# A change to a kernel

A Trainium2 kernel in Tile for eight cores. Each change is traced through the code before it is run; then its result is given, and at the end why.

## The inputs

From the reference program:

~~~python
kernel_name = 'mk_sandwich_d1_jaxref_r8_e17496'
~~~

The reference program's inputs, by name, type and shape, before any split over the cores:

~~~text
L0_attn_x: bfloat16 [8, 256, 128]
L0_attn_w_in: bfloat16 [384, 128]
L0_attn_b_in: bfloat16 [384]
L0_attn_w_out: bfloat16 [128, 128]
L0_attn_b_out: bfloat16 [128]
L0_ffn_centroid: bfloat16 [8, 128]
L0_ffn_Wg: bfloat16 [8, 128, 342]
L0_ffn_bg: bfloat16 [8, 342]
L0_ffn_W1: bfloat16 [8, 128, 342]
L0_ffn_b1: bfloat16 [8, 342]
L0_ffn_W2: bfloat16 [8, 342, 128]
L0_ffn_b2: bfloat16 [8, 128]
~~~

## The kernel

This version passes the check below.

~~~python
import concourse.bass as bass
from concourse import mybir
from concourse.kernels.custom_comms.operand import get_peer_info
from concourse.libnrt import PhysicalAddress, logical_to_physical_core_id
from concourse.masks import make_identity
F32 = mybir.dt.float32
BF16 = mybir.dt.bfloat16
ALU = mybir.AluOpType
ACT = mybir.ActivationFunctionType
B, L, D = 8, 256, 128
NE, H = 8, 342
CH = 125
NK = -(-NE * H // CH)
def chunk_rows(k):
    return min(CH, NE * H - CH * k)
def first_chunk(e):
    return H * e // CH
def last_chunk(e):
    return (H * (e + 1) - 1) // CH
def bias_chunk(e):
    return 3 * e if e < NE - 1 else NK - 2
EPS = 1e-5
FILL_B = 2
def input_shard_spec():
    return {"L0_attn_x": (("core_a", "core_b", "hbm"), None, None)}
def kernel(tc, ins, outs):
    nc = tc.nc
    out = outs[0]
    with (
        tc.sbuf_pool(name="const", bufs=1) as cp,
        tc.sbuf_pool(name="work", bufs=2) as wp,
        tc.psum_pool(name="pgu", bufs=5) as pgu,
        tc.psum_pool(name="py", bufs=1) as py,
    ):
        mine = [cp.tile([128, D], BF16, name=f"mine{j}") for j in range(2)]
        every = [nc.dram_tensor(f"every{j}", [B, 128, D], BF16, kind="Internal") for j in range(2)]
        with tc.manual_schedule():
            compute(tc, ins, cp, wp, pgu, py, mine)
        with tc.collective(replica_groups=[list(range(8))], shared_outs=[e[:] for e in every], sems=2) as coll:
            for arm in tc.SwitchCoreId([mybir.EngineType.Pool], n=128):
                rank = arm.logical % 8
                base = arm.logical - rank
                dst = core_at(base, arm)
                total = sum(lanes(core_at(base + r, arm), dst).bit_count() for r in range(8))
                for j in range(2):
                    coll.remote_dma(
                        every[j][rank], mine[j][:], remote_sem=coll.sems[j],
                        pid=dst.pnc, routing_id=dst.rid, dma_engine_mask=lanes(core_at(arm.logical, arm), dst),
                    )
                    if rank == 0:
                        coll.wait_inc(coll.sems[j], total, acquire=[every[j][:]])
        with tc.If(nc.sync.partition_id() == 0):
            for j in range(2):
                nc.sync.dma_start(out=out[:, 128 * j:128 * j + 128, :], in_=every[j][:])
def core_at(logical, arm):
    return PhysicalAddress.from_phys(logical_to_physical_core_id(logical, arm.node_id_4), arm.node_id_4)
def lanes(src, dst):
    return get_peer_info(src, dst).peer_dma_mask
def compute(tc, ins, cp, wp, pgu, py, mine):
    nc = tc.nc
    x_d = ins["L0_attn_x"]
    w_in, b_in = ins["L0_attn_w_in"], ins["L0_attn_b_in"]
    w_out, b_out = ins["L0_attn_w_out"], ins["L0_attn_b_out"]
    cen_d = ins["L0_ffn_centroid"]
    wg_d, bg_d = ins["L0_ffn_Wg"], ins["L0_ffn_bg"]
    w1_d, b1_d = ins["L0_ffn_W1"], ins["L0_ffn_b1"]
    w2_d, b2_d = ins["L0_ffn_W2"], ins["L0_ffn_b2"]
    V, S, P, G = nc.vector, nc.scalar, nc.tensor, nc.gpsimd
    RNG = range(2)
    def const(shape, dt, name):
        return cp.tile(shape, dt, name=name)
    x = const([128, 2, D], BF16, "x")
    wo = const([128, D], BF16, "wo")
    wv = const([128, D], BF16, "wv")
    bv = const([128, 1], BF16, "bv")
    bo = const([128, 1], BF16, "bo")
    wv_src = w_in[:, :].rearrange("(h s) i -> h s i", s=24)
    nc.sync.dma_start(out=wo[:], in_=w_out[:, :])
    nc.sync.dma_start(out=wv[:], in_=wv_src[:, 16:24, :])
    nc.sync.dma_start(out=x[:], in_=x_d[0].rearrange("(j p) d -> p j d", j=2))
    nc.sync.dma_start(out=bv[:], in_=b_in[:].rearrange("(h s) -> h s", s=24)[:, 16:24])
    nc.sync.dma_start(out=bo[:], in_=b_out[:].rearrange("(p o) -> p o", o=1))
    wg = const([128, NE, H], BF16, "wg")
    w1 = const([128, NE, H], BF16, "w1")
    w2 = const([CH + 1, NK, D], BF16, "w2")
    w2_flat = w2_d.rearrange("e h d -> (e h) d")
    full = [0, 6, 11, 16, NK - 1]
    shared = {}
    for e in range(1, NE):
        k, r = first_chunk(e), H * e - CH * first_chunk(e)
        shared[e, k] = (const([CH, D], BF16, f"wz{e}"), r, CH)
        if r <= 64:
            shared[e - 1, k] = (const([CH, D], BF16, f"wa{e}"), 0, r)
    def down_parts(e):
        for k in range(first_chunk(e), last_chunk(e) + 1):
            hi = min(chunk_rows(k), H * (e + 1) - CH * k)
            if (e, k) in shared:
                yield k, CH, shared[e, k][0][:]
            else:
                n = CH + 1 if k == bias_chunk(e) else hi
                yield k, n, w2[:n, k]
    idf = const([128, 128], F32, "idf")
    make_identity(nc, idf[:])
    cen = const([NE, D], BF16, "cen")
    bgn = const([NK - 1, CH], BF16, "bgn")
    b1n = const([NK - 1, CH], BF16, "b1n")
    PEB = 4
    npe = (NK - 1 - PEB) // 2 + 1
    brow = const([128, npe, CH], BF16, "brow")
    G.dma_start(out=cen[:], in_=cen_d[:, :])
    for t, src in ((bgn, bg_d), (b1n, b1_d)):
        G.dma_start(out=t[:], in_=src.rearrange("e h -> (e h)")[:CH * (NK - 1)].rearrange("(k p) -> k p", p=CH))
    G.dma_start(out=w2[CH:CH + 1, 0:NK - 3:3, :], in_=b2_d[:NE - 1, :].rearrange("(o e) d -> o e d", o=1))
    iota_i = const([128, NE], mybir.dt.int32, "iota_i")
    G.iota(iota_i[:], [[1, NE]], base=0, channel_multiplier=0)
    half = const([128, 4], F32, "half")
    G.memset(half[:], 0.5)
    nhalf = const([128, 1], F32, "nhalf")
    G.memset(nhalf[:], -0.5)
    quart = const([128, 128], F32, "quart")
    G.memset(quart[:], 0.25)
    iota_f = const([128, NE], F32, "iota_f")
    G.tensor_copy(iota_f[:], iota_i[:])
    junk = const([128, 512], BF16, "junk")
    V.memset(junk[:], 0.0)
    eps = const([128, 1], F32, "eps")
    V.memset(eps[:], EPS)
    ones = const([128, 256], BF16, "ones")
    V.memset(ones[:], 1.0)
    for t, lo, hi in shared.values():
        V.memset(t[:], 0.0)
    V.memset(brow[:, :3], 0.0)
    tail = const([chunk_rows(NK - 1), 2], BF16, "tail")
    for e in range(0, NE, 2):
        nc.sync.dma_start(out=wg[:, e:e + 2, :], in_=wg_d[e:e + 2].rearrange("e d h -> d e h"))
        nc.sync.dma_start(out=w1[:, e:e + 2, :], in_=w1_d[e:e + 2].rearrange("e d h -> d e h"))
        lo, hi = full[e // 2], full[e // 2 + 1]
        nc.sync.dma_start(out=w2[:CH, lo:hi], in_=w2_flat[CH * lo:CH * hi].rearrange("(k p) d -> p k d", p=CH))
        if e == 2:
            nc.sync.dma_start(out=w2[CH:CH + 1, NK - 2, :], in_=b2_d[NE - 1:, :])
            for i, src in enumerate((bg_d, b1_d)):
                nc.sync.dma_start(out=tail[:, i:i + 1], in_=src.rearrange("e h -> (e h)")[CH * (NK - 1):].rearrange("(p o) -> p o", o=1))
            nc.sync.dma_start(out=w2[:chunk_rows(NK - 1), NK - 1], in_=w2_flat[CH * (NK - 1):])
        if e > 0:
            for key in sorted(shared, key=lambda key: key[1]):
                if e - 3 < key[0] < e if e < NE - 2 else key[0] >= e - 2:
                    t, lo, hi = shared[key]
                    nc.sync.dma_start(out=t[lo:hi], in_=w2_flat[CH * key[1] + lo:CH * key[1] + hi])
    warm = const([128, 1], F32, "warm")
    S.activation(warm[:], eps[:], ACT.Sqrt)
    hb = [const([CH + 1, 2, D], BF16, f"hb{i}") for i in range(6)]
    hl = [[const([CH + (c == 0), D], BF16, f"hl{j}{c}") for c in range(2)] for j in RNG]
    cb = const([128, 128], BF16, "cb")
    V.tensor_scalar(cb[:], idf[:], 1.0 / D, None, ALU.subtract)
    idb = const([128, 128], BF16, "idb")
    V.tensor_copy(idb[:], idf[:])
    V.memset(brow[:, 3:], 0.0)
    bg_pe = bg_d.rearrange("e h -> (e h)")[CH * PEB:CH * (PEB + 2 * npe - 1)]
    G.dma_start(out=brow[0:1, 0:npe - 1], in_=bg_pe[:2 * CH * (npe - 1)].rearrange("(o k p) -> o k p", o=1, p=2 * CH)[:, :, :CH])
    G.dma_start(out=brow[0:1, npe - 1], in_=bg_pe[2 * CH * (npe - 1):].rearrange("(o p) -> o p", o=1))
    for t in (hb[0], hb[3], hl[0][0], hl[1][0]):
        G.memset(t[96:CH + 1], 1.0)
    def bank():
        return pgu.tile([128, 512], F32, name="gu")
    def ybank(name):
        return py.tile([128, 512], F32, name=name)
    pb, wps, pq, p1w, pz0, pz1 = [bank() for _ in range(5)] + [ybank("ya")]
    pw = p1w[:, :256]
    prt = [pz1[:, 256:264]]
    p1, pq, pb, pz0, pz1 = [t[:, :D] for t in (p1w, pq, pb, pz0, pz1)]
    pz = [pz0, pz1]
    def fill(n, cols):
        for _ in range(n):
            P.matmul(wps[:, :cols], junk[:, :128], junk[:, :cols], start=True, stop=True)
    fill(4, 512)
    P.matmul(p1, wo[:], cb[:], start=True, stop=True)
    fill(4, 128)
    p1h = const([128, D], BF16, "p1h")
    p1l = const([128, D], BF16, "p1l")
    S.copy(p1h[:], p1)
    wsum = const([128, 1], F32, "wsum")
    wjunk = const([128, D], F32, "wjunk")
    S.activation(wjunk[:], wv[:], ACT.Copy, accum_out=wsum[:])
    V.tensor_tensor(p1l[:], p1, p1h[:], ALU.subtract)
    pxt = ybank("yx")[:, :192].bitcast(BF16).rearrange("p (a d) -> p a d", d=D)
    xt = const([128, 2, D], BF16, "xt")
    xst = const([128, 2, 6], F32, "xst")
    mv1 = const([128, 2, 2], F32, "mv1")
    sd1 = const([128, 2], F32, "sd1")
    r1 = const([128, 2], F32, "r1")
    xc = const([128, 2, D], F32, "xc")
    mh = const([128, 1], BF16, "mh")
    ml = const([128, 1], BF16, "ml")
    P.matmul(pq, wv[:], p1h[:], start=True, stop=False)
    P.matmul(pq, wv[:], p1l[:], start=False, stop=False)
    for j in RNG:
        P.transpose(pxt[:, j, :], x[:, j, :], idb[:])
    V.tensor_scalar(mh[:], wsum[:], -1.0 / D, None, ALU.mult)
    V.scalar_tensor_tensor(ml[:], wsum[:], -1.0 / D, mh[:], ALU.mult, ALU.subtract)
    V.bn_stats(xst[:, 0, :], x[:, 0, :])
    V.tensor_copy(xt[:], pxt[:, 0:2, :])
    V.bn_stats(xst[:, 1, :], x[:, 1, :])
    for j in RNG:
        V.bn_aggr(mv1[:, j, :], xst[:, j, :])
    def bcast(col):
        return col[:, 0:1].to_broadcast([128, 128])
    P.matmul(pq, bcast(mh), p1h[:], start=False, stop=False)
    P.matmul(pq, bcast(mh), p1l[:], start=False, stop=False)
    P.matmul(pq, bcast(ml), p1h[:], start=False, stop=True)
    qh = const([128, D], BF16, "qh")
    ql = const([128, D], BF16, "ql")
    S.copy(qh[:], pq)
    S.activation(sd1[:], mv1[:, :, 1], ACT.Sqrt, bias=eps[:, 0:1])
    V.tensor_tensor(ql[:], pq, qh[:], ALU.subtract)
    V.tensor_scalar(xc[:, 0, :], x[:, 0, :], mv1[:, 0, 0:1], None, ALU.subtract)
    V.reciprocal(r1[:], sd1[:])
    V.tensor_scalar(xc[:, 1, :], x[:, 1, :], mv1[:, 1, 0:1], None, ALU.subtract)
    P.matmul(pb, bcast(bv), p1h[:], start=True, stop=False)
    P.matmul(pb, bcast(bv), p1l[:], start=False, stop=False)
    P.matmul(pb, bcast(bo), cb[:], start=False, stop=True)
    bc = const([128, D], F32, "bc")
    S.copy(bc[:], pb)
    for j in RNG:
        P.matmul(pz[j], xt[:, j, :], qh[:], start=True, stop=False)
    for j in RNG:
        P.matmul(pz[j], xt[:, j, :], ql[:], start=False, stop=True)
    y = const([128, 2, D], F32, "y")
    sq = const([128, 2, D], F32, "sq")
    v2 = const([128, 2], F32, "v2")
    e3 = const([128, 2], F32, "e3")
    sd2 = const([128, 2], F32, "sd2")
    r2 = const([128, 2], F32, "r2")
    x1 = const([128, 2, D], F32, "x1")
    w = const([128, 2, D], F32, "w")
    v3 = const([128, 2], F32, "v3")
    sd3 = const([128, 2], F32, "sd3")
    r3 = const([128, 2], F32, "r3")
    yx = const([128, 2, D], F32, "yx")
    c3 = const([128, 2], F32, "c3")
    u3 = const([128, 2], F32, "u3")
    xs = const([128, 2, D], BF16, "xs")
    xsT = const([128, 2, D], BF16, "xsT")
    wT = const([128, 2, D], F32, "wT")
    ct = const([128, NE], F32, "ct")
    csq = const([128, NE], F32, "csq")
    bp = const([CH, 2, NK], F32, "bp")
    rr = const([128, 2], F32, "rr")
    s2 = const([128, 2], F32, "s2")
    pc2 = pq[:, :NE]
    ybt = ybank("yb")
    pxs = ybt[:, :128].bitcast(BF16).rearrange("p (a d) -> p a d", d=D)
    prt.append(ybt[:, 256:264])
    pct = ybt[:, 128:128 + NE // 2].bitcast(BF16)
    c2 = const([128, NE], F32, "c2")
    P.transpose(pct, cen[:], idb[:NE, :NE])
    fill(12, 256)
    for k, bn in enumerate((bgn, b1n)):
        P.transpose(pxt[:CH, 2, NK * k:NK * k + NK - 1], bn[:], idb[:NK - 1, :NK - 1])
    for j in RNG:
        V.scalar_tensor_tensor(y[:, j, :], pz[j], r1[:, j:j + 1], bc[:], ALU.mult, ALU.add)
    for j in RNG:
        S.activation(sq[:, j, :], y[:, j, :], ACT.Square, scale=D ** -0.5, accum_out=v2[:, j:j + 1])
    S.activation(sd2[:], v2[:], ACT.Sqrt, bias=eps[:, 0:1])
    for j in RNG:
        V.scalar_tensor_tensor(yx[:, j, :], y[:, j, :], 2.0 / D, xc[:, j, :], ALU.mult, ALU.mult, accum_out=c3[:, j:j + 1])
    V.tensor_scalar(ct[:], pct, -2.0, None, ALU.mult)
    V.tensor_tensor(csq[:], ct[:], ct[:], ALU.mult)
    G.tensor_scalar(e3[:], v2[:], 1.0 + EPS, EPS * EPS, ALU.mult, ALU.add)
    for j in RNG:
        V.scalar_tensor_tensor(u3[:, j:j + 1], mv1[:, j, 1:2], sd2[:, j:j + 1], c3[:, j:j + 1], ALU.mult, ALU.add)
    for j in RNG:
        V.scalar_tensor_tensor(w[:, j, :], xc[:, j, :], sd2[:, j:j + 1], y[:, j, :], ALU.mult, ALU.add)
        S.activation(sd3[:, j:j + 1], u3[:, j:j + 1], ACT.Sqrt, bias=e3[:, j:j + 1], scale=sd2[:, j:j + 1])
    tl = const([128, 1], F32, "tl")
    S.activation(tl[:], sd3[:, 1:2], ACT.Silu)
    P.matmul(pc2, quart[:], csq[:], start=True, stop=True)
    fill(3, 256)
    G.tensor_tensor(v3[:], u3[:], sd2[:], ALU.mult)
    G.tensor_tensor(v3[:], v3[:], v2[:], ALU.add)
    G.tensor_scalar(v3[:], v3[:], float(D), None, ALU.mult)
    for j in RNG:
        P.transpose(pw[:, j * D:(j + 1) * D], w[:, j, :], idf[:])
    V.reciprocal(r3[:, 0:1], sd3[:, 0:1])
    V.tensor_copy(c2[:], pc2)
    V.reciprocal(r3[:, 1:2], sd3[:, 1:2])
    for j in RNG:
        V.tensor_scalar(xs[:, j, :], w[:, j, :], r3[:, j:j + 1], None, ALU.mult)
    G.tensor_tensor(rr[:], r3[:], r3[:], ALU.mult)
    G.tensor_tensor(s2[:], v3[:], rr[:], ALU.mult)
    V.tensor_copy(wT[:].rearrange("p a b -> p (a b)"), pw)
    for j in RNG:
        P.transpose(pxs[:, j, :], xs[:, j, :], idb[:])
        fill(FILL_B, 128)
    V.tensor_copy(xsT[:], pxs)
    V.tensor_copy(bp[:, :, :NK - 1], pxt[:CH, 2, :2 * NK].rearrange("p (k c) -> p k c", k=2)[:, :, :NK - 1])
    V.reciprocal(r2[:], sd2[:])
    xsTf = xsT[:].rearrange("p a b -> p (a b)")
    wgf = wg[:].rearrange("p e h -> p (e h)")
    w1f = w1[:].rearrange("p e h -> p (e h)")
    banks = {}
    def on_pe(k):
        return k >= PEB and (k - PEB) % 2 == 0
    def gate_up(k, between=None):
        n = chunk_rows(k)
        t = bank()
        g, u = t[:n, :256], (ybank("yx") if k == 0 else t)[:n, 256:]
        cols = slice(CH * k, CH * k + n)
        if between is not None:
            logits(between)
        if on_pe(k):
            P.matmul(g, brow[:, (k - PEB) // 2, :n], ones[:], start=True, stop=False)
        P.matmul(g, wgf[:, cols], xsTf, start=not on_pe(k), stop=True)
        P.matmul(u, w1f[:, cols], xsTf, start=True, stop=True)
        banks[k] = g, u
    def silu(k, name, cols=slice(0, 256)):
        g = banks[k][0][:, cols]
        s = wp.tile(list(g.shape), BF16, name=name)
        if on_pe(k):
            S.activation(s[:], g, ACT.Silu)
        else:
            S.activation(s[:], g, ACT.Silu, bias=bp[:chunk_rows(k), 0, k:k + 1])
        return s
    def glu(k, out, s, cols=slice(0, 256)):
        V.scalar_tensor_tensor(out, banks[k][1][:, cols], bp[:chunk_rows(k), 1, k:k + 1], s[:], ALU.add, ALU.mult)
    def down(e, ye, j, h):
        parts = list(down_parts(e))
        for i, (k, n, rhs) in enumerate(parts):
            P.matmul(ye, h(k, j)[:n], rhs, start=(i == 0), stop=(i == len(parts) - 1))
    we = const([128, 2, NE], F32, "we")
    acc = [const([128, D], F32, f"acc{j}") for j in RNG]
    def gather(e, ye, eng, js=RNG):
        for j in js:
            on_dve = e == NE - 1 or (e % 2 == 1 and j == 1) or (e == NE - 2 and j == 0)
            if on_dve != (eng is V):
                continue
            if on_dve:
                V.scalar_tensor_tensor(acc[j][:], ye[j], we[:, j, e:e + 1], acc[j][:], ALU.mult, ALU.add)
            elif e == 0:
                S.activation(acc[j][:], ye[j], ACT.Copy, scale=we[:, j, e:e + 1])
            else:
                t = wp.tile([128, D], F32, name=f"t{j}")
                S.activation(t[:], ye[j], ACT.Copy, scale=we[:, j, e:e + 1])
                G.tensor_tensor(acc[j][:], acc[j][:], t[:], ALU.add)
    S16 = [128, 2, NE]
    d2 = const(S16, F32, "d2")
    top = const([128, 2, 8], F32, "top")
    idx = const([128, 2, 8], mybir.dt.uint32, "idx")
    idxf = const([128, 2, 2], F32, "idxf")
    dist = const([128, 2, 2], F32, "dist")
    df = const([128, 2], F32, "df")
    th = const([128, 2], F32, "th")
    w0 = const([128, 2], F32, "w0")
    msk = const([128, 2, 2, NE], F32, "msk")
    def top2(j):
        V.max(top[:, j, :], d2[:, j, :])
        V.max_index(idx[:, j, :], top[:, j, :], d2[:, j, :])
    def logits(j):
        P.matmul(prt[j], wT[:, j, :], ct[:], start=True, stop=True)
        if j == 0:
            V.scalar_tensor_tensor(d2[:, 0, :], prt[0], r3[:, 0:1], c2[:], ALU.mult, ALU.add)
            top2(0)
    for k in range(5):
        gate_up(k, {0: 0, 2: 1}.get(k))
    def route(c):
        if c == 0:
            V.scalar_tensor_tensor(d2[:, 1, :], prt[1], r3[:, 1:2], c2[:], ALU.mult, ALU.add)
        elif c == 1:
            top2(1)
            G.tensor_tensor(dist[:], top[:, :, 0:2], s2[:].unsqueeze(2).to_broadcast([128, 2, 2]), ALU.add)
            G.tensor_scalar(dist[:], dist[:], 1e-12, None, ALU.max)
            G.tensor_tensor(dist[:], dist[:], half[:].rearrange("p (a b) -> p a b", a=2), ALU.pow)
            G.tensor_tensor(df[:], dist[:, :, 0], dist[:, :, 1], ALU.subtract)
        else:
            V.tensor_copy(idxf[:], idx[:, :, 0:2])
            for k in RNG:
                V.tensor_tensor(msk[:, k], iota_f[:].unsqueeze(1).to_broadcast(S16), idxf[:, :, k:k + 1].to_broadcast(S16), ALU.is_equal)
            G.tensor_tensor(msk[:, 0], msk[:, 0], msk[:, 1], ALU.subtract)
    ye = {}
    gather_at = {(0, 0): 9, (0, 1): 9, (1, 0): 10, (1, 1): 11, (2, 0): 12, (2, 1): 13, (3, 0): 14, (3, 1): 13,
                 (4, 0): 16, (4, 1): 17, (5, 0): 19, (5, 1): 19}
    down_at = {e: last_chunk(e) for e in range(NE - 1)}
    down_at[2], down_at[3] = 9, 11
    for k in range(NK - 2):
        s = silu(k, f"s{k % 3}")
        if k == 14:
            G.tensor_copy(bp[:chunk_rows(NK - 1), :, NK - 1], tail[:])
        if k == 7:
            S.activation(th[:], df[:], ACT.Tanh, scale=0.5)
            G.tensor_scalar(w0[:], th[:], 0.5, 0.5, ALU.mult, ALU.add)
            G.tensor_tensor(we[:], msk[:, 0], w0[:].unsqueeze(2).to_broadcast(S16), ALU.mult)
            G.tensor_tensor(we[:], we[:], msk[:, 1], ALU.add)
            for j in RNG:
                G.tensor_scalar(x1[:, j, :], w[:, j, :], r2[:, j:j + 1], mv1[:, j, 0:1], ALU.mult, ALU.add)
        glu(k, hb[k % 6][:chunk_rows(k)].rearrange("p a b -> p (a b)"), s)
        if k < 3:
            route(k)
        for (e, j), at in gather_at.items():
            if k == at:
                gather(e, ye[e], V, (j,))
                gather(e, ye[e], S, (j,))
        for e in range(NE - 1):
            if k == down_at[e]:
                ye[e] = [ybank("ya"), ybank("yb")] if e % 2 else [ybank("yx"), ybank("yb")] if e == NE - 2 else [ybank("yx")] * 2
                ye[e] = [ye[e][j][:, j * D:(j + 1) * D] for j in RNG]
                for j in RNG:
                    down(e, ye[e][j], j, lambda k, j: hb[k % 6][:, j, :])
        if k + 5 < NK:
            gate_up(k + 5)
    e = NE - 1
    yp, ye = ye[e - 1], [ybank("ya")[:, :D], None]
    fst = [const([128, 6], F32, f"fst{j}") for j in RNG]
    mv4 = [const([128, 2], F32, f"mv4{j}") for j in RNG]
    sd4 = [const([128, 1], F32, f"sd4{j}") for j in RNG]
    tl2 = const([128, 1], F32, "tl2")
    r4 = [const([128, 1], F32, f"r4{j}") for j in RNG]
    ac = [const([128, D], F32, f"ac{j}") for j in RNG]
    sl = {}
    for j in RNG:
        for k in (NK - 2, NK - 1):
            sl[j, k] = silu(k, f"sl{j}{k}", slice(j * D, (j + 1) * D))
    gather(e - 1, yp, S, (1,))
    S.activation(tl2[:], eps[:], ACT.Sqrt)
    def glu_last(j, k):
        glu(k, hl[j][k - NK + 2][:chunk_rows(k)], sl[j, k], slice(j * D, (j + 1) * D))
    def down_last(j):
        down(e, ye[j], j, lambda k, j: hl[j][k - NK + 2] if k > NK - 3 else hb[k % 6][:, j, :])
    glu_last(0, NK - 2)
    glu_last(0, NK - 1)
    down_last(0)
    glu_last(1, NK - 2)
    gather(e - 1, yp, V, (0,))
    glu_last(1, NK - 1)
    ye[1] = ybank("yx")[:, :D]
    down_last(1)
    gather(e, ye, V, (0,))
    V.bn_stats(fst[0][:], acc[0][:])
    gather(e, ye, V, (1,))
    V.bn_aggr(mv4[0][:], fst[0][:])
    S.activation(sd4[0][:], mv4[0][:, 1:2], ACT.Sqrt, bias=eps[:, 0:1])
    V.bn_stats(fst[1][:], acc[1][:])
    V.tensor_scalar(ac[0][:], acc[0][:], mv4[0][:, 0:1], None, ALU.subtract)
    V.bn_aggr(mv4[1][:], fst[1][:])
    S.activation(sd4[1][:], mv4[1][:, 1:2], ACT.Sqrt, bias=eps[:, 0:1])
    V.reciprocal(r4[0][:], sd4[0][:])
    V.scalar_tensor_tensor(mine[0][:], ac[0][:], r4[0][:], x1[:, 0, :], ALU.mult, ALU.add)
    V.tensor_scalar(ac[1][:], acc[1][:], mv4[1][:, 0:1], None, ALU.subtract)
    V.reciprocal(r4[1][:], sd4[1][:])
    V.scalar_tensor_tensor(mine[1][:], ac[1][:], r4[1][:], x1[:, 1, :], ALU.mult, ALU.add)
~~~

## The check

Each version is built for the chip and then run in the instruction-level simulator with its race detector on. The run must end, and the outputs must be finite and agree with the reference within bounds. A version can fail by a data race, a semaphore race, a deadlock, NaN or inf, wrong values, a read of memory that it has not written, or a refusal by the build. The simulator fills memory that was never written with NaN and refuses most reads of bytes that still belong to an earlier tile. Tile gives a tile its slot at its first write; tiles of one tag take their slots in the order in which the code first writes them, while other ready work may be reordered; a deadlock over slots is found when the kernel is built. The race detector takes semaphore waits and drains, with what follows from them, as order. Queue order serves between TensorE's matmuls and transposes, except in the row-tile case below; on another engine it does not order a compute instruction's write after an earlier compute instruction's read, whatever the distance. It also counts as data races, when nothing orders them, two engines on one PSUM bank and 32-partition quadrant, reads included; two matmuls from different row tiles of one tiling mode into one bank and quadrant; and two Pool instructions in which different Q7 cores both read or both write the same 16 partitions, the cores being counted from each operand's start partition. A wait on an engine's compute instruction covers its earlier compute instructions. Most reads of SBUF or PSUM bytes last written under another tensor's name are refused, padding included.

## Change 1, to the kernel above

~~~diff
--- before.py
+++ after.py
@@ -321,6 +321,9 @@
             S.activation(s[:], g, ACT.Silu, bias=bp[:chunk_rows(k), 0, k:k + 1])
         return s
     def glu(k, out, s, cols=slice(0, 256)):
+        if k in (5, 13):
+            G.tensor_tensor(out, banks[k][1][:, cols], s[:], ALU.mult)
+            return
         V.scalar_tensor_tensor(out, banks[k][1][:, cols], bp[:chunk_rows(k), 1, k:k + 1], s[:], ALU.add, ALU.mult)
     def down(e, ye, j, h):
         parts = list(down_parts(e))
~~~

### Trace

1. The diff has one hunk, inside `glu`. For `k in (5, 13)` it issues `G.tensor_tensor(out, banks[k][1][:, cols], s[:], ALU.mult)` and returns, so the `V.scalar_tensor_tensor` with the bias `bp[:, 1, k]` is skipped. It touches the up half of the bank held in `banks[k][1]`, the buffer `hb[k % 6]` and the tile `s`. No tag, shape or semaphore line changes.

2. Which calls reach the branch? The loop `for k in range(NK - 2)` calls `glu(k, hb[k % 6][:chunk_rows(k)]..., s)`. NE * H = 2736 and CH = 125, so NK = -(-2736 // 125) = 22 and the loop covers k = 0..19. Trip k = 0 takes the old path; k = 5 and k = 13 take the new one; k = 19 takes the old one. `glu_last` passes k = 20 and 21, which never match. Two Pool instructions are therefore added, both at build time through Python ints, so the branch is certainly traced.

3. Where does the second operand live? `gate_up(k)` does `t = bank()` and `g, u = t[:n, :256], (ybank("yx") if k == 0 else t)[:n, 256:]`, then `banks[k] = g, u`. `bank()` is `pgu.tile([128, 512], F32, name="gu")`, and `pgu` comes from `tc.psum_pool(name="pgu", bufs=5)`. For k = 5, `gate_up(5)` is issued at the end of trip 0, u is columns 256..511 of a 2 KiB PSUM bank, on partitions 0..124. For k = 13 it is the same, issued in trip 8. So in1 position `banks[k][1][:, cols]` is a PSUM access pattern in both cases, with cols = 0..255.

4. Is a PSUM operand legal on `G`? `G` is `nc.gpsimd`. The Trainium skill's PSUM page says that GpSimd has no PSUM read or write port and that any GpSimd op with a PSUM operand fails the back end's verifier ("GPSIMD Instructions cannot access PSUM"). The engine is named explicitly, so there is no choice of engine that could move the instruction elsewhere. Do the other Pool instructions in the kernel ever name PSUM? `G.tensor_tensor(acc[j][:], acc[j][:], t[:], ALU.add)` reads `acc` and `t` from SBUF pools, and the gather path first moves `ye[j]` out through `S.activation(t[:], ye[j], ...)`. `G.tensor_scalar(e3[:], v2[:], ...)`, the `dist`, `msk`, `we` and `x1` lines all use `cp` tiles. So the new line is the only Pool access to PSUM, and it is refused.

5. Are the other operands in order? `out` is `hb[5]` for k = 5 and `hb[1]` for k = 13, rows 0..124, as a 125 x 256 BF16 pattern in SBUF; `s` is a `wp` tile of shape [125, 256], BF16, written by `silu`. Shapes agree with u at 125 x 256. Those two operands raise nothing.

6. What would the values be if the instruction did run? The old line computes (u + b1) * s. The new one computes u * s, without b1 for 125 hidden units at k = 5 and again at k = 13. `gate_up` puts only the gate bias on the PE: `on_pe(k)` adds `brow`, loaded from `bg_d`, to g, and u gets a lone matmul with `start=True, stop=True`. Nothing else adds b1 for these chunks. Chunk 5 spans hidden rows 625..749 and chunk 13 spans 1625..1749, touching experts 1, 2, 4 and 5. The values would thus lack b1 if that bias is nonzero; its drawn values are not printed here. This comes only after a build that accepts the instruction.

7. Order and slots: Tile tracks the accesses of the new instructions like any other, with waits on the matmul for u, on `silu` for s, and on earlier readers of `hb[5]` and `hb[1]`. The write to `hb` now comes from Pool, and `down` waits for it by the same tracking. The release of the `gu` slot would follow the Pool read; no cycle arises, because that read depends only on earlier work.

8. Weighing: the PSUM operand on Pool is met on every schedule and before any simulation, because it is a property of the instruction itself. The missing bias in step 6 would be wrong values, but needs a build that passes. The forecast is a refusal by the build over an operand that the engine cannot reach.

Verdict before the run: the build refuses it (chance of passing: 2 in 100).

### Result

The version was refused by the build.

~~~text
ValueError: I-457 (InstTensorTensor): ins[0], tensor 'gu_409', is in PSUM, which the Pool engine (nc.gpsimd) cannot read or write, and the compiler refuses it. Issue this instruction on nc.vector or nc.scalar, or give it a tensor in SBUF
~~~

## Trying a fix

Step 4 found it: ins[0], 'gu_409', is the PSUM operand `banks[k][1][:, cols]`, which Pool cannot reach. Step 6 found the lost b1. A repair must let VectorE add the bias into an SBUF tile and leave the product on Pool.

~~~diff
--- before.py
+++ after.py
@@ -323,5 +323,7 @@
     def glu(k, out, s, cols=slice(0, 256)):
         if k in (5, 13):
-            G.tensor_tensor(out, banks[k][1][:, cols], s[:], ALU.mult)
+            ub = wp.tile([CH, 256], F32, name="ub")
+            V.tensor_scalar(ub[:], banks[k][1][:, cols], bp[:chunk_rows(k), 1, k:k + 1], None, ALU.add)
+            G.tensor_tensor(out, ub[:], s[:], ALU.mult)
             return
         V.scalar_tensor_tensor(out, banks[k][1][:, cols], bp[:chunk_rows(k), 1, k:k + 1], s[:], ALU.add, ALU.mult)
~~~

Pool now reads only `ub` and `s` and writes `hb[5]` or `hb[1]`, all SBUF from partition 0. The bias is added in F32 as before. The new tag costs two slots of 1 KiB per partition and is written twice, so no slot is awaited. The mixed F32 and BF16 inputs on Pool and the unseen space total are small risks. Chance of passing: 92 in 100.

The patched version passed the check.

The run confirms that Pool takes an F32 and a BF16 input from SBUF here, that the values agree within bounds and that the `ub` tiles fit; it was not made on a chip. The patch cures the fault. It gives up part of the move: VectorE still runs one instruction for each of chunks 5 and 13, as many as before the change, for the bias add, and Pool waits for it. The try's "must let VectorE add the bias" is too strict: ScalarE can read PSUM too, as the message says. No other printed Pool line reads PSUM.

## Why change 1 failed

The rule that decides the case is that GpSimd has no PSUM port; the message states it, and so does the Trainium skill's PSUM page. Before the change every `glu` call ran `V.scalar_tensor_tensor` on VectorE, which can read PSUM, and the same instruction added the bias `bp[:, 1, k]`.

On a chip. The build refuses this version, so no program exists and nothing reaches a chip.

The trace in hindsight. The forecast was right, and by the true cause. Steps 3 and 4 decided it.

Two steps have a slip that does not touch the forecast. Step 3 says "in1 position"; the message counts that operand as `ins[0]`, the first input. Step 7 has the new write wait on earlier readers of `hb[5]`, but k = 5 is the first trip that uses `hb[5]`, so it has none; only `hb[1]` at k = 13 has earlier readers.

Recounted and sound: NK = 22, `hb[5]` and `hb[1]`, rows 625 to 749 and 1625 to 1749, experts 1, 2, 4 and 5 (H = 342 puts the borders at 684 and 1710).

The missing b1 of step 6 was not run, since the patched version adds it back. The patched version built with the Pool writes to `hb[5]` and `hb[1]` and passed without a race or a deadlock. Step 7's release of the `gu` slot by a Pool read was not run: there VectorE reads the bank.

To carry over. When a change moves an instruction to `nc.gpsimd`, trace every operand back to its pool: one that comes from a PSUM pool makes the build refuse the kernel.
